# A change to a kernel

A Trainium2 kernel in raw Bass. Each change is traced through the code before it is run; then its result is given, and at the end why.

## The inputs

From the reference program:

~~~python
kernel_name = 'mk_seq_postln_d1_jaxref_r8_3568e0'
~~~

The reference program's inputs, by name, type and shape:

~~~text
L0_attn_x: float32 [2, 1024, 128]
L0_attn_Wq: float32 [128, 128]
L0_attn_bq: float32 [128]
L0_attn_Wk: float32 [128, 128]
L0_attn_bk: float32 [128]
L0_attn_Wv: float32 [128, 128]
L0_attn_bv: float32 [128]
L0_attn_Wo: float32 [128, 128]
L0_attn_bo: float32 [128]
L0_attn_Wpk: float32 [128, 128]
L0_attn_bpk: float32 [128]
L0_attn_Wpq: float32 [128, 128]
L0_attn_bpq: float32 [128]
L0_attn_rel_emb: float32 [128, 128]
L0_ffn_W1: float32 [8, 128, 256]
L0_ffn_b1: float32 [8, 256]
L0_ffn_W3: float32 [8, 128, 256]
L0_ffn_b3: float32 [8, 256]
L0_ffn_W2: float32 [8, 256, 128]
L0_ffn_b2: float32 [8, 128]
L0_ffn_Wg: float32 [128, 8]
L0_ffn_bg: float32 [8]
L0_ffn_Wf: float32 [128, 128]
L0_ffn_bf: float32 [128]
~~~

## The kernel

This version passes the check below. Parts that the changes do not touch are left out, as marked.

~~~python
import concourse.bass as bass
from concourse import mybir
from contextlib import ExitStack
F32 = mybir.dt.float32
BF16 = mybir.dt.bfloat16
F32R = mybir.dt.float32r
ALU = mybir.AluOpType
ACT = mybir.ActivationFunctionType
AX_X = mybir.AxisListType.X
B, T, D = 2, 1024, 128
H, DK = 16, 8
P = 128
NT = T // P
UNITS = B * H
S = 128
HALF = S // 2
ROWS = 48
NEAR = 3 * P
# ... lines 19 to 36 left out
def load_parts(sp, scratch, u, order, dst, done):
    if order is Q_ORDER:
        for r0, reps, part in ((0, 3, 0), (24, 2, 1), (40, 1, 2)):
            sp.dma_start(dst[r0:r0 + 8 * reps], bass.AP(scratch, (u * 3 + part) * DK * T,
                                                        [[0, reps], [T, DK], [1, T]])).then_inc(done, 16)
    else:
        for r0, parts in ((0, 3), (24, 2), (40, 1)):
            sides = [[0, 2]] if len(dst.shape) == 3 else []
            sp.dma_start(dst[r0:r0 + 8 * parts], bass.AP(scratch, u * 3 * DK * T,
                                                         [[T, parts * DK]] + sides + [[1, T]])).then_inc(done, 16)
def prologue(nc, a, scr, keep):
    ctx = ExitStack()
    with ctx:
# ... lines 50 to 76 left out
        ps = [ctx.enter_context(nc.psum_tensor(f"pp{i}", [P, QH], F32)) for i in range(8)]
# ... lines 78 to 91 left out
        def table_rows(queue, which, order, done):
            for r, part in enumerate(order):
                src = bass.AP(scr["tab"], part * P * 2 * S + which * S, [[2 * S, DK], [DK * 2 * S, H], [1, S]])
                queue.dma_start(keep["tab"][8 * r:8 * r + 8, which, :, :], src).then_inc(done, 16)
        @block.sync
        def _(sp):
# ... lines 98 to 106 left out
            sp.dma_start(bass.AP(scr["ring"], S, [[2 * S, P], [P * 2 * S, 4 * NT], [1, S]]),
                         zeros[:].unsqueeze(1).to_broadcast([P, 4 * NT, S])).then_inc(stored, 16)
            def store_chunk(c):
                which, b = CHUNKS[c]
                sp.wait_ge(split, c + 1)
                if which == 2:
                    sp.dma_start(scr["far"][:], farparts).then_inc(keep["far_stored"], 16)
                    return
                for part in range(3):
                    dst = bass.AP(scr[("qparts", "kparts")[which]], (b * H * 3 + part) * DK * T,
# ... lines 117 to 121 left out
            for part in range(3):
                sp.dma_start(scr["tab"][part], posparts[:, part, :]).then_inc(tab_out, 16)
# ... lines 124 to 127 left out
            load_parts(sp, scr["qparts"], 0, Q_ORDER, keep["rawq"][0], keep["raw_in"][0])
            load_parts(sp, scr["kparts"], 0, K_ORDER, keep["rawk"][0], keep["raw_in"][0])
# ... lines 130 to 139 left out
        def _(pool):
# ... lines 141 to 165 left out
            for half, bound in ((0, HALF), (1, HALF + S)):
                m = keep["pmask"][half * HALF:(half + 1) * HALF, :]
                nc.gpsimd.affine_select(out=m, in_=m, compare_op=ALU.is_ge, fill=0.0,
                                        base=bound - 1 - half * HALF, pattern=[[-1, S]],
# ... lines 170 to 178 left out
        def _(pe):
# ... lines 180 to 194 left out
            for g in range(2):
                o = bank()
                for i in range(4):
                    src = rel_sb[:] if g == 1 and i >= 2 else w_sb[:, 4 * g + i, :]
                    perm = turn[:] if g == 1 and i == 3 else keep["ident"][:]
                    last = nc.tensor.transpose(o[:, i * P:(i + 1) * P], src, perm)
# ... lines 201 to 299 left out
        def _(v):
# ... lines 301 to 305 left out
            def rest_parts(src, rem, out, done):
                step(nc.vector.tensor_tensor(rem, src, out[0], ALU.subtract))
# ... lines 308 to 311 left out
                if c >= 3:
                    v.wait_ge(split, c - 2)
                nc.vector.tensor_tensor(rest[:, c % 3, :], chunk_src(*CHUNKS[c]), chunk_part(*CHUNKS[c], 0),
                                        ALU.subtract).then_inc(rest_done, 1)
            def third(c):
                v.wait_ge(rest_done, c + 1)
                v.wait_ge(second_part, c + 1)
                nc.vector.tensor_tensor(chunk_part(*CHUNKS[c], 2), rest[:, c % 3, :], chunk_part(*CHUNKS[c], 1),
                                        ALU.subtract).then_inc(split, 1)
            rest_of(0)
            rest_of(1)
            v.wait_ge(copied, POS + 1)
            v.wait_ge(masks, 4)
            nc.vector.tensor_scalar(posrel[:, 0:S], pos[:, 0, :], pos[:, 0, 0:1], None, ALU.subtract)
            nc.vector.tensor_scalar(posrel[:, S:S + 1], pos[:, 1, 1:2], pos[:, 1, 0:1], None, ALU.subtract)
            step(nc.vector.tensor_scalar(posrel[:, S + 1:2 * S], pos[:, 1, 1:S], pos[:, 1, 0:1], None, ALU.subtract))
            for which, col, at in ((0, 0, 0), (0, S - 1, H), (1, 0, 0), (1, 1, H)):
                last = nc.vector.tensor_scalar(ends[:, which, at:at + H], hmask[:], pos[:, which, col:col + 1],
                                               None, ALU.mult)
            last.then_inc(ends_set, 1)
            third(0)
            step(nc.vector.tensor_copy(posparts[:, 0, :], posrel[:]))
            rest_parts(posrel[:], posrest[:], [posparts[:, i, :] for i in range(3)], pos_split)
            third(1)
            rest_of(2)
            rest_of(3)
            third(2)
            rest_of(4)
            third(3)
            third(4)
            v.wait_ge(brow_in, 32)
            for g in range(4):
                v.wait_ge(pe_bank, V_AT + g + 1)
                nc.vector.tensor_tensor(keep["v"][:, 4 * g:4 * g + 4, :],
                                        ps[(V_AT + g) % 8][:].rearrange("p (t d) -> p t d", d=D),
                                        bv_row[:].unsqueeze(1).to_broadcast([P, 4, D]), ALU.add).then_inc(v_done, 1)
def attention(nc, a, scr, keep):
    ctx = ExitStack()
    with ctx:
        def sb(name, shape, dt=F32):
            return ctx.enter_context(nc.sbuf_tensor(name, shape, dt))
        def sem(name):
            return ctx.enter_context(nc.semaphore(name))
        ident, identb = keep["ident"], keep["identb"]
        tab = keep["tab"]
        qst, kst = ([keep[n][:, i] for i in range(4)] for n in ("qst", "kst"))
        rawq, rawk = keep["rawq"], keep["rawk"]
        vst = [sb(f"vst{i}", [P, NT, 32]) for i in range(2)]
        raw = [sb(f"raw{i}", [P, 2, NT, S]) for i in range(2)]
        fix = sb("fix", [P, NT, S])
        skew = [sb(f"skew{i}", [P, 2, NT, NEAR]) for i in range(2)]
        near = [sb(f"near{i}", [P, NT, NEAR]) for i in range(2)]
        probs = keep["probs"]
        st = sb("st", [P, NT, 3])
        mx = sb("mx", [P, NT])
        mparts = sb("mparts", [P, 2, NT], BF16)
        mrow = sb("mrow", [2 * NT, P], BF16)
        pvs = [sb(f"pvs{i}", [P, QH]) for i in range(2)]
        m_hat = sb("m_hat", [P, NT])
        csum = sb("csum", [P, NT, DK + 1])
        crec = sb("crec", [P, NT])
        nat = [ctx.enter_context(nc.psum_tensor(f"nat{i}", [P, T], F32)) for i in range(2)]
        tps = [ctx.enter_context(nc.psum_tensor(f"tps{i}", [P, QH], F32)) for i in range(2)]
        pv = ctx.enter_context(nc.psum_tensor("pv", [P, QH], F32))
        misc = ctx.enter_context(nc.psum_tensor("misc", [P, QH], F32))
        misc_b = misc[:].bitcast(BF16)
        zeroed = sem("zeroed")
        raw_in = keep["raw_in"]
        unit_in = [sem(f"unit_in{i}") for i in range(4)]
        v_zero, v_ones, v_set = sem("v_zero"), sem("v_ones"), sem("v_set")
        raw_done, raw_copied = sem("raw_done"), sem("raw_copied")
        fix_done, rel_done, fix_early, rel_early = (sem(n) for n in ("fix_done", "rel_done", "fix_early", "rel_early"))
        skew_out = [sem(f"skew_out{i}") for i in range(2)]
        skew_in = [sem(f"skew_in{i}") for i in range(2)]
        nat_done, near_done, far_done = sem("nat_done"), sem("near_done"), sem("far_done")
        m_step, m_done, mT_done, m_copied, m_rows = (sem(n) for n in ("m_step", "m_done", "mT_done", "m_copied", "m_rows"))
        xb_done = sem("xb_done")
        m_hat_done, sub_done = sem("m_hat_done"), sem("sub_done")
        t_done, exp_done = sem("t_done"), sem("exp_done")
        pv_done, pv_copied = sem("pv_done"), sem("pv_copied")
# ... lines 392 to 397 stand in the diff
            lo, hi = near_cols(t)
            return [(i + 1, c0, c1) for i, (c0, c1) in enumerate(((0, lo), (hi, T))) if c1 > c0]
        FAR = [sum(len(far_pieces(t)) for t in range(n)) for n in range(NT + 1)]
        def slots():
            return range(-SLOTS_BEFORE, UNITS + SLOTS_AFTER)
        def unit(u):
            return 0 <= u < UNITS
        def rel_count(u, kind):
            return 2 * (u - 1) + kind + 1
        def t_tiles(s, t):
            u, i = (s - 1, t - 3) if t >= 3 else (s - 2, t + 5)
            return (u, (2 * i, 2 * i + 1)) if unit(u) else (u, ())
        PV_AT = {5: (1, 0), 7: (1, 1), 1: (2, 2), 3: (2, 3)}
        FIN_AT = 4
        MT_AT = 1
        RAW_AT = {2: 0, 3: 1, 5: 2, 6: 3}
        EARLY = SLOTS_BEFORE
        SUB_AT = {0: (0, 1), 1: (2, 3), 2: (4, 5), 3: (6, 7)}
        block = ctx.enter_context(nc.Block())
        @block.sync
        def _(sp):
            sp.wait_ge(keep["parts_stored"][0], 16 * 6)
            for s in slots():
                u = s + 2
                if u == H:
                    sp.wait_ge(keep["parts_stored"][1], 16 * 6)
                if unit(u) and u > 0:
                    i = u % 2
                    if u >= 2:
                        sp.wait_ge(raw_done, 4 * (u - 1))
                    load_parts(sp, scr["qparts"], u, Q_ORDER, rawq[i], raw_in[i])
                    load_parts(sp, scr["kparts"], u, K_ORDER, rawk[i], raw_in[i])
                u = s + 1
                if u == 0:
                    sp.wait_ge(keep["far_stored"], 16)
                if unit(u):
                    i = u % 4
                    if u >= 4:
                        sp.wait_ge(t_done, 16 * (u - 3))
                    done = unit_in[i]
                    load_parts(sp, scr["qparts"], u, Q_ORDER, qst[i], done)
                    load_parts(sp, scr["kparts"], u, K_ORDER, kst[i], done)
                    for kind, dst in enumerate((qst[i][A_L:A_L + 3], qst[i][A_R:A_R + 3], kst[i][B_L:B_L + 3, 0],
                                                kst[i][B_R:B_R + 3, 1])):
                        row = ((u // H) * 4 + kind) * H + u % H
                        sp.dma_start(dst, bass.AP(scr["far"], row * 3 * T, [[T, 3], [1, T]])).then_inc(done, 16)
                u = s + 1
                if unit(u):
# ... lines 446 to 452 stand in the diff
                        else:
                            sp.wait_ge(rel_done, rel_count(u, kind))
                        dst = bass.AP(scr["ring"], ring + kind * NT * P * 2 * S, [[2 * S, P], [P * 2 * S, NT], [1, S]])
                        sp.dma_start(dst, raw[i][:, kind, :, :]).then_inc(skew_out[kind], 16)
                    if u >= 2:
                        sp.wait_ge(near_done, NT * (u - 1))
# ... lines 459 to 473 stand in the diff
            for i in range(2):
                nc.gpsimd.memset(vst[i][:, :, DK:DK + 1], 1.0).then_inc(v_ones, 1)
            def set_v(u):
                if u >= 2:
                    pool.wait_ge(pv_done, 4 * (u - 1))
                else:
                    pool.wait_ge(v_ones, 2)
                b, h = u // H, u % H
                nc.gpsimd.tensor_copy(vst[u % 2][:, :, 0:DK], keep["v"][:, b * NT:(b + 1) * NT, h * DK:(h + 1) * DK])\
                    .then_inc(v_set, 1)
            for s in slots():
                u = s + 2
                if not unit(u):
                    if unit(s):
                        set_v(s)
                    if s == UNITS:
                        nc.gpsimd.tensor_tensor(keep["xb"][:], keep["xb"][:],
                                                keep["bo_row"][:].unsqueeze(1).to_broadcast([P, B * NT, D]),
                                                ALU.add).then_inc(xb_done, 1)
                    continue
                r = raw[u % 2]
                for kind in range(2):
                    if kind == 1 and unit(s):
                        set_v(s)
                    if u == 0:
                        continue
                    pool.wait_ge(raw_copied, 4 * u + 2 * kind + 2)
                    if rel_count(u, kind) >= 2:
                        pool.wait_ge(rel_done, rel_count(u, kind) - 1)
                    mask, col = ((keep["cmask"], S - 1), (keep["pmask"], 0))[kind]
                    for t in range(NT):
                        last = nc.gpsimd.tensor_scalar(fix[:, t, :], mask[:], r[:, kind, t, col:col + 1], 0.0,
                                                       ALU.mult, ALU.add)
                    last.then_inc(fix_done, 1)
                    pool.wait_ge(fix_done, rel_count(u, kind))
                    nc.gpsimd.tensor_tensor(r[:, kind], r[:, kind], fix[:], ALU.subtract).then_inc(rel_done, 1)
        @block.tensor
        def _(pe):
# ... lines 512 to 518 stand in the diff
                    if u == 0:
# ... lines 520 to 526 stand in the diff
                o, q, k = nat[t % 2], qst[u % 4], kst[u % 4]
                pk = skew[u % 2][:, 1]
                edge = min(t * P + HALF, T)
                started = set()
                for side, c0, c1 in ((0, 0, edge), (1, edge, T)):
                    for b0 in (0, QH):
                        l, r = max(c0, b0), min(c1, b0 + QH)
                        if r > l:
                            nc.tensor.matmul(o[:, l:r], q[0:BASE_ROWS, t * P:(t + 1) * P], k[0:BASE_ROWS, side, l:r],
                                             start=b0 not in started, stop=False, skip_group_check=True)
                            started.add(b0)
                for kt, p1, x0 in ((t - 1, P, 2 * P), (t, P, P), (t + 1, HALF, 0)):
                    if 0 <= kt < NT:
                        c = kt * P
                        last = nc.tensor.matmul(o[:, c:c + p1], pk[0:p1, kt, x0:x0 + P], ident[0:p1, 0:p1],
                                                start=False, stop=True, is_transpose=True, skip_group_check=True)
                last.then_inc(nat_done, 1)
            def transposed(u, n):
                kt, half = n // 2, n % 2
                g = 16 * u + n
                if g >= 2:
                    pe.wait_ge(exp_done, g - 1)
                elif g == 0:
                    pe.wait_ge(raw_copied, 4 * EARLY)
                pe.wait_ge(sub_done, NT * u + min(NT, kt + 2))
                o, q, k = tps[n % 2], qst[u % 4], kst[u % 4]
                G = near[u % 2]
                h0, h1 = half * QH, (half + 1) * QH
                first, last = True, None
                n0, n1 = max(h0, (kt - 1) * P), min(h1, kt * P + P + HALF)
                for side, c0, c1 in ((1, h0, min(h1, (kt - 1) * P)), (0, max(h0, kt * P + P + HALF), h1)):
                    if c1 > c0:
                        last = nc.tensor.matmul(o[:, c0 - h0:c1 - h0], k[0:T_ROWS, side, kt * P:(kt + 1) * P],
                                                q[0:T_ROWS, c0:c1], start=first, stop=False, skip_group_check=True)
                        first = False
                if n1 > n0:
                    for qt, p1, x0 in ((kt - 1, P, 2 * P), (kt, P, P), (kt + 1, HALF, 0)):
                        c = qt * P
                        if h0 <= c < h1 and 0 <= qt < NT:
                            last = nc.tensor.matmul(o[:, c - h0:c - h0 + p1], G[0:p1, qt, x0:x0 + P],
                                                    ident[0:p1, 0:p1], start=first, stop=True,
                                                    is_transpose=True, skip_group_check=True)
                            first = False
                last.then_inc(t_done, 1)
            for s in slots():
                for t in range(NT):
                    if unit(s):
                        natural(s, t)
                    if t == MT_AT and unit(s - 1):
                        u = s - 1
                        pe.wait_ge(m_done, u + 1)
                        if unit(s + 1):
                            pe.wait_ge(raw_copied, 4 * (s + 2))
                        elif unit(s - 3):
                            pe.wait_ge(fin_done, s - 2)
                        nc.tensor.transpose(misc_b[0:2 * NT, 0:P], mparts[:].rearrange("p a t -> p (a t)"), identb[:])\
                            .then_inc(mT_done, 1)
                    u, tiles = t_tiles(s, t)
                    if tiles and tiles[0] == 0:
                        pe.wait_ge(m_rows, 16 * (u + 1))
                    for n in tiles:
                        transposed(u, n)
                    if t in PV_AT:
                        lag, g = PV_AT[t]
                        u = s - lag
                        if unit(u):
                            pe.wait_ge(exp_done, 16 * u + 4 * g + 4)
                            if g == 0:
                                pe.wait_ge(v_set, u + 1)
                            if g == 0 and u >= 1:
                                pe.wait_ge(pv_copied, u)
                            for j in range(4):
                                last = nc.tensor.matmul(pv[32 * j:32 * j + 32, :], vst[u % 2][:, 2 * g + j // 2, :],
                                                        probs[:, 4 * g + j, :], start=g == 0, stop=g == 3)
                            last.then_inc(pv_done, 1)
                    if t == FIN_AT and unit(s - 2):
                        u = s - 2
                        pe.wait_ge(pv_copied, u + 1)
                        if unit(s + 2):
                            pe.wait_ge(raw_copied, 4 * (s + 2) + 2)
# ... lines 607 to 631 left out
                            last = nc.tensor.matmul(bank[:, i * P:(i + 1) * P], lhs, tab[:, kind, u % H, :],
                                                    start=True, stop=True)
                        last.then_inc(raw_done, 1)
        @block.scalar
        def _(act):
            for s in slots():
                for t in range(NT):
                    u, tiles = t_tiles(s, t)
                    for n in tiles:
                        g = 16 * u + n
                        act.wait_ge(t_done, g + 1)
                        if g == 0:
                            for b in range(B):
                                act.wait_ge(keep["parts_stored"][b], 16 * 6)
                            act.wait_ge(keep["far_stored"], 16)
                            act.wait_ge(keep["rows_in"], 16 * 3)
                        if u >= 1:
                            act.wait_ge(pv_done, 4 * (u - 1) + n // 4 + 1)
                        nc.scalar.activation(probs[:, n, :], tps[n % 2][:], ACT.Exp, scale=SCALE).then_inc(exp_done, 1)
                    if t == MT_AT and unit(s - 1):
                        u = s - 1
                        act.wait_ge(mT_done, u + 1)
                        if u >= 1:
                            act.wait_ge(m_rows, 16 * u)
                        nc.scalar.activation(mrow[:], misc_b[0:2 * NT, 0:P], ACT.Copy).then_inc(m_copied, 1)
                        act.wait_ge(m_copied, u + 1)
                        act.dma_start(qst[u % 4][M_ROW:T_ROWS, :].rearrange("r (t c) -> r t c", c=P), mrow[:])\
                            .then_inc(m_rows, 16)
                    if t == 3 and unit(s - 2):
                        u = s - 2
                        act.wait_ge(pv_done, 4 * u + 4)
                        if u >= 2:
                            act.wait_ge(finT_done, u - 1)
                        nc.scalar.activation(pvs[u % 2][:], pv[:], ACT.Copy).then_inc(pv_copied, 1)
                    if t in RAW_AT and unit(s + 2):
                        u, r = s + 2, RAW_AT[t]
                        kind, half = r // 2, r % 2
                        act.wait_ge(raw_done, 4 * u + r + 1)
                        if u >= 2:
                            act.wait_ge(skew_out[kind], 16 * (u - 1))
                        bank = (misc, tps[0], tps[1], pv)[r] if u < EARLY else misc
                        nc.scalar.activation(raw[u % 2][:, kind, 4 * half:4 * half + 4, :].rearrange("p t s -> p (t s)"),
                                             bank[:], ACT.Copy).then_inc(raw_copied, 1)
        @block.vector
        def _(v):
            nc.vector.memset(st[:], LOW).then_inc(m_step, 1)
            v.wait_ge(m_step, 1)
            steps = [1]
            for kind, (mask, col) in enumerate(((keep["cmask"], S - 1), (keep["pmask"], 0))):
                v.wait_ge(raw_copied, 2 * kind + 2)
                if kind == 1:
                    v.wait_ge(rel_early, 1)
                r, tmp = raw[0], near[1][:, :, 0:S]
                for t in range(NT):
                    last = nc.vector.tensor_scalar(tmp[:, t, :], mask[:], r[:, kind, t, col:col + 1], None, ALU.mult)
                last.then_inc(fix_early, 1)
                v.wait_ge(fix_early, kind + 1)
                nc.vector.tensor_tensor(r[:, kind], r[:, kind], tmp, ALU.subtract).then_inc(rel_early, 1)
            v.wait_ge(rel_early, 2)
            def m_wait(ins):
                steps[0] += 1
                ins.then_inc(m_step, 1)
                v.wait_ge(m_step, steps[0])
            def finish(u):
                v.wait_ge(finT_done, u + 1)
                nc.vector.tensor_reduce(csum[:].rearrange("p (h t) n -> p h t n", h=2),
                                        misc[:].rearrange("p (t r h n) -> p h t n r", t=4, r=2, h=2)[:, :, :, 0:DK + 1, :],
                                        AX_X, ALU.add).then_inc(fin_step, 1)
                v.wait_ge(fin_step, 2 * u + 1)
                nc.vector.reciprocal(crec[:], csum[:, :, DK]).then_inc(fin_step, 1)
                v.wait_ge(fin_step, 2 * u + 2)
                b, h = u // H, u % H
                nc.vector.tensor_tensor(keep["ctx"][:, b * NT:(b + 1) * NT, h * DK:(h + 1) * DK],
                                        csum[:, :, 0:DK], crec[:].unsqueeze(2).to_broadcast([P, NT, DK]),
                                        ALU.mult).then_inc(fin_done, 1)
            for s in slots():
                for t in range(NT):
                    if unit(s):
                        u = s
                        v.wait_ge(nat_done, NT * u + t + 1)
# ... lines 712 to 718 stand in the diff
                        x0 = lo - (t - 1) * P
                        x1 = x0 + hi - lo
                        nc.vector.tensor_tensor_reduce(out=near[u % 2][:, t, x0:x1], in0=nat[t % 2][:, lo:hi],
                                                       in1=skew[u % 2][:, 0, t, x0:x1], scale=1.0, scalar=LOW,
                                                       op0=ALU.add, op1=ALU.max,
                                                       accum_out=st[:, t, 0:1]).then_inc(near_done, 1)
                        for piece, c0, c1 in far_pieces(t):
                            nc.vector.reduce_max(st[:, t, piece:piece + 1], nat[t % 2][:, c0:c1], AX_X)\
                                .then_inc(far_done, 1)
                    if t == FIN_AT and unit(s - 2):
                        finish(s - 2)
                    if t in SUB_AT and unit(s - 1):
                        u = s - 1
                        if t == 0:
                            v.wait_ge(m_hat_done, u + 1)
                        for i in SUB_AT[t]:
                            lo, hi = near_cols(i)
                            g = near[u % 2][:, i, lo - (i - 1) * P:hi - (i - 1) * P]
                            nc.vector.tensor_scalar(g, g, m_hat[:, i:i + 1], None, ALU.add).then_inc(sub_done, 1)
                if unit(s):
                    v.wait_ge(near_done, NT * (s + 1))
                    v.wait_ge(far_done, FAR[NT] * (s + 1))
                    m_wait(nc.vector.tensor_reduce(mx[:], st[:], AX_X, ALU.max))
                    if s >= 1:
                        v.wait_ge(mT_done, s)
                        v.wait_ge(m_done, s)
                    m_wait(nc.vector.tensor_scalar(mparts[:, 0, :], mx[:], -1.0, None, ALU.mult))
                    nc.vector.scalar_tensor_tensor(out=mparts[:, 1, :], in0=mx[:], scalar=-1.0, in1=mparts[:, 0, :],
                                                   op0=ALU.mult, op1=ALU.subtract).then_inc(m_done, 1)
                    v.wait_ge(m_done, s + 1)
                    nc.vector.tensor_tensor(m_hat[:], mparts[:, 0, :], mparts[:, 1, :], ALU.add).then_inc(m_hat_done, 1)
def ffn(nc, a, keep, out):
    ctx = ExitStack()
    NTOK = B * NT
    GROUPS = NTOK // 4
    GATE = 5
    FIRST_DOWN = GATE + 8
    HS = FIRST_DOWN + 2
    with ctx:
        def sb(name, shape, dt=F32):
            return ctx.enter_context(nc.sbuf_tensor(name, shape, dt))
        def sem(name):
            return ctx.enter_context(nc.semaphore(name))
        ident = keep["ident"]
        w1 = sb("w1", [P, NE, HID])
        w3 = sb("w3", [P, NE, HID])
        w1_hi, w3_hi, w1_lo, w3_lo = (sb(n, [P, NE, HID], F32R) for n in ("w1_hi", "w3_hi", "w1_lo", "w3_lo"))
        x_hi, x_lo = (sb(n, [P, NTOK, P], F32R) for n in ("x_hi", "x_lo"))
        w2 = sb("w2", [P, NE, 2, D])
        b1 = sb("b1", [P, NE, 2])
        b3 = sb("b3", [P, NE, 2])
        wg = sb("wg", [P, NE])
        bg = sb("bg", [P, NE])
        wf = sb("wf", [P, D])
        bf = sb("bf", [P, D])
        b2rep = sb("b2rep", [P, D])
        tile_mask = sb("tile_mask", [P, NTOK])
        later = sb("later", [P, NE, NE])
        b2diag = sb("b2diag", [P, NTOK, D])
        xT = sb("xT2", [P, NTOK, P])
        y = sb("y", [P, NTOK, D])
        x1 = sb("x1", [P, NTOK, D])
        stats = sb("stats", [P, NTOK, 6])
        mv = sb("mv", [P, NTOK, 2])
        rstd = sb("rstd", [P, NTOK])
        logit = sb("logit", [P, NTOK, NE])
        gmax = sb("gmax", [P, NTOK])
        gate = sb("gate", [P, NTOK, NE])
        beats = sb("beats", [P, NTOK, NE, NE])
        ties = sb("ties", [P, NTOK, NE, NE])
        rank = sb("rank", [P, NTOK, NE])
        gw = sb("gw", [P, NTOK, NE])
        gwT = sb("gwT", [P, P])
        acc = keep["v"]
        h3b = [sb(f"h3b{i}", [P, QH]) for i in range(2)]
        hg = [sb(f"hg{i}", [P, QH]) for i in range(2)]
        hs = [keep["probs"][:, i] for i in range(HS)]
        epsc = sb("epsc", [P, 1])
        warm = sb("warm", [P, 1])
        ps = [ctx.enter_context(nc.psum_tensor(f"pf{i}", [P, QH], F32)) for i in range(8)]
        UP = 5
# ... lines 800 to 885 left out
        def _(pe):
            def transposes(g, src, bank, done):
                for i in range(4):
                    last = nc.tensor.transpose(ps[bank][:, i * P:(i + 1) * P], src[:, 4 * g + i, :], ident[:])
# ... lines 890 to 932 left out
            for n, (g, e, c) in enumerate(units):
# ... lines 934 to 940 left out
                for j, w_h, w_l in ((2 * n, w3_hi, w3_lo), (2 * n + 1, w1_hi, w1_lo)):
# ... lines 942 to 946 left out
                    o, cols = ps[j % UP], slice(c * P, (c + 1) * P)
                    nc.tensor.matmul(o[:], w_h[:, e, cols], x_h, start=True, stop=False)
                    nc.tensor.matmul(o[:], w_l[:, e, cols], x_h, start=False, stop=False)
                    if n == 0:
                        pe.wait_ge(x_lo_first, 1)
                    nc.tensor.matmul(o[:], w_h[:, e, cols], x_l, start=False, stop=True).then_inc(up, 1)
# ... lines 953 to 1186 left out
def build(nc, a, out):
    scr = {
        "qparts": nc.dram_tensor("qparts", [UNITS, 3, DK, T], BF16, kind="Internal"),
        "kparts": nc.dram_tensor("kparts", [UNITS, 3, DK, T], BF16, kind="Internal"),
        "far": nc.dram_tensor("far_rows", [P, 3, T], BF16, kind="Internal"),
        "tab": nc.dram_tensor("pos_parts", [3, P, 2 * S], BF16, kind="Internal"),
        "ring": nc.dram_tensor("skew_ring", [2, 2, NT * P, 2 * S], F32, kind="Internal"),
    }
    ctx = ExitStack()
    with ctx:
# ... lines 1197 to 1205 left out
        with stacks:
            keep["tab"] = stacks.enter_context(nc.sbuf_tensor("tab", [ROWS, 2, H, S], BF16))
# ... lines 1208 to 1215 left out
            prologue(nc, a, scr, keep)
            attention(nc, a, scr, keep)
# ... lines 1218 to 1231 left out
~~~

## The check

Each version is built for the chip and then run in the instruction-level simulator with its race detector on. The run must end, and the outputs must be finite and agree with the reference within bounds. A version can fail by a data race, a semaphore race, a deadlock, NaN or inf, wrong values, a read of memory that it has not written, or a refusal by the build. The simulator fills memory that was never written with NaN and refuses most reads of bytes that still belong to an earlier tile.

## Change 1, to the kernel above

~~~diff
--- before.py
+++ after.py
@@ -392,6 +392,7 @@
         finT_done, fin_step, fin_done = sem("finT_done"), sem("fin_step"), sem("fin_done")
         LOADS = 3 + 3 + 2 + 2
         RAW_LOADS = 6
+        SKEW_LOADS = 4
         def near_cols(t):
             return max(0, (t - 1) * P), min(T, (t + 2) * P)
         def far_pieces(t):
@@ -446,7 +447,7 @@
                     i = u % 2
                     ring = i * 2 * NT * P * 2 * S
                     if u >= 2:
-                        sp.wait_ge(skew_in[i], 32 * (u // 2))
+                        sp.wait_ge(skew_in[i], SKEW_LOADS * 16 * (u // 2))
                     for kind in range(2):
                         if u == 0:
                             sp.wait_ge(rel_early, kind + 1)
@@ -459,15 +460,18 @@
                         sp.wait_ge(nat_done, NT * (u - 1))
                     for kind in range(2):
                         sp.wait_ge(skew_out[kind], 16 * (u + 1))
-                        src = bass.AP(scr["ring"], ring + kind * NT * P * 2 * S,
-                                      [[2 * S - 1, P], [P * 2 * S, NT], [1, 2 * S]])
-                        sp.dma_start(skew[i][:, kind, :, HALF:HALF + 2 * S], src).then_inc(skew_in[i], 16)
+                        for p0 in (0, HALF):
+                            src = bass.AP(scr["ring"], ring + kind * NT * P * 2 * S + p0 * (2 * S - 1) + p0,
+                                          [[2 * S - 1, HALF], [P * 2 * S, NT], [1, S + HALF]])
+                            sp.dma_start(skew[i][p0:p0 + HALF, kind, :, HALF + p0:2 * HALF + p0 + S], src)\
+                                .then_inc(skew_in[i], 16)
         @block.gpsimd
         def _(pool):
             for i in range(2):
-                for c in (0, NEAR - HALF):
-                    nc.gpsimd.memset(skew[i][:, :, :, c:c + HALF].rearrange("p a t c -> p (a t) c"), 0.0)\
-                        .then_inc(zeroed, 1)
+                for p0, cols in ((0, ((0, HALF), (2 * S, NEAR))), (HALF, ((0, S), (2 * S + HALF, NEAR)))):
+                    for c0, c1 in cols:
+                        nc.gpsimd.memset(skew[i][p0:p0 + HALF, :, :, c0:c1].rearrange("p a t c -> p (a t) c"), 0.0)\
+                            .then_inc(zeroed, 1)
             for i in range(2):
                 nc.gpsimd.memset(vst[i][:], 0.0).then_inc(v_zero, 1)
             pool.wait_ge(v_zero, 2)
@@ -512,7 +516,7 @@
             def natural(u, t):
                 n = NT * u + t
                 if n == 0:
-                    pe.wait_ge(zeroed, 4)
+                    pe.wait_ge(zeroed, 8)
                     pe.wait_ge(keep["rows_in"], 16 * 3)
                 if t == 0:
                     pe.wait_ge(unit_in[u % 4], 16 * LOADS * (u // 4 + 1))
@@ -520,7 +524,7 @@
                         for _ in range(WARM_UP):
                             nc.tensor.matmul(nat[0][:, 0:2 * S], identb[:], keep["cmask"][:].bitcast(BF16),
                                              start=True, stop=True)
-                    pe.wait_ge(skew_in[u % 2], 32 * (u // 2 + 1))
+                    pe.wait_ge(skew_in[u % 2], SKEW_LOADS * 16 * (u // 2 + 1))
                 if n >= 2:
                     pe.wait_ge(near_done, n - 1)
                     pe.wait_ge(far_done, FAR[NT] * ((n - 2) // NT) + FAR[(n - 2) % NT + 1])
@@ -712,7 +716,7 @@
                         if t in (0, NT // 2) and u >= 2:
                             v.wait_ge(t_done, 16 * (u - 2) + (10 if t == 0 else 16))
                         if t == 0 and u == 0:
-                            v.wait_ge(zeroed, 4)
+                            v.wait_ge(zeroed, 8)
                         if t == 0 and u >= 1:
                             v.wait_ge(m_step, steps[0])
                         lo, hi = near_cols(t)
~~~

### Trace

1. Hunks in order.
- New constant `SKEW_LOADS = 4`.
- Sync wait before the ring store: `skew_in[i]` target goes from `32 * (u // 2)` to `64 * (u // 2)`.
- Ring-to-`skew[i]` load: one DMA per kind (128 partitions, 256 columns, landing at 64:320) becomes two per kind (64 partitions, 192 columns each), with new source offsets.
- GpSimd memsets of `skew[i]`: two full-partition memsets per buffer become four half-partition ones, so `zeroed` ends at 8.
- PE wait `zeroed` 4 becomes 8.
- PE wait `skew_in[u % 2]` becomes `64 * (u // 2 + 1)`.
- Vector wait `zeroed` 4 becomes 8.

2. Old mapping. S = 128, HALF = 64, NEAR = 384. With base = ring + kind·NT·P·256, partition p, tile t and element j read address base + 255p + t·P·256 + j, for j in 0..255, and land at column 64 + j. Ring row p starts at 256p, so the address is offset j − p within row p. Columns 0:128 of a row hold `raw` data and columns 128:256 hold the zeros stored in the prologue.
- For j < p the offset is negative and falls in row p−1 at column 256 + j − p ≥ 129, which is zero.
- For p ≤ j < p + 128 the element is data, so data lands at columns 64 + p to 192 + p.
- For j ≥ p + 128 the element is zero.

3. New mapping, p0 = 0. Partitions 0..63, j in 0..191, address base + 255p + j, destination columns `HALF + p0 : 2*HALF + p0 + S` = 64:256, width 192, matching `[1, S + HALF]`. The column is 64 + j as before. The data band for p = 63 ends at column 254, inside the window. The dropped columns 256:320 had j ≥ 192 > p + 128, so they were zeros.

4. New mapping, p0 = 64. Partition p = 64 + q, address base + 64·255 + 64 + 255q + j' = base + 255p + (64 + j'). Destination columns are 128:320, so the column is 128 + j' = 64 + (64 + j'). With j = 64 + j' in 64..255 this is the old mapping exactly.
- p = 64: data at j = 64..191, columns 128..255.
- p = 127: data at j = 127..254, columns 191..318.
- The dropped j in 0..63 satisfy j < p, so they were zeros from the previous row.

The values in `skew` agree with the old ones provided the dropped columns are zeroed.

5. Bounds. The largest address is for i = 1, kind = 1, t = 7, p = 127, j = 255: 255·127 + 255 = 32640, below P·256 = 32768. The new reads are a subset of the old ones, and each stays inside its tile block.

6. Memset coverage. Is any column left unwritten?
- p0 = 0: memsets cover 0:64 and 256:384, the DMA covers 64:256. The union is 0:384.
- p0 = 64: memsets cover 0:128 and 320:384 (2S + HALF = 320), the DMA covers 128:320. The union is again 0:384.

The PE reads `pk[0:p1, kt, x0:x0 + P]` with x0 in 0, 128, 256, and the vector engine reads `skew[u % 2][:, 0, t, x0:x1]`. Both find every byte written, and no later write touches the zeroed columns.

7. Memset against DMA. The sync queue does not wait on `zeroed`, so the first skew load may run alongside the memsets. Do they share bytes? For partitions 0..63 the DMA writes 64:256 against memsets at 0:64 and 256:384. For partitions 64..127 it writes 128:320 against 0:128 and 320:384. The ranges are disjoint in both halves, and the four memsets of one buffer are disjoint from each other, so no order is needed among these writes.

8. Operand legality. The memsets start at partition 0 or 64 with 64 partitions, in SBUF, on GpSimd. `keep["pmask"][half * HALF:(half + 1) * HALF, :]` shows that a GpSimd operand starting at partition 64 builds. The rearrange `(a t)` merges a (step NT·NEAR) with t (step NEAR), which is a uniform step of 384 over 16 counts, unaffected by the column slice. The DMA source is [64, 8, 192] and the destination [64, 8, 192], fp32 on both sides, with partitions in dim 0. Descriptors number 64·8 = 512 per DMA, far under the per-engine limit.

9. `zeroed`. The count is 2 buffers × 2 halves × 2 ranges = 8 increments, all from one engine. Both printed waits now ask for 8, the full total, so they pass only when every memset has completed. The neighbours on GpSimd are the `vst` memsets on `v_zero`, which touch other tensors.

10. `skew_in[i]` counts. Each unit issues 2 kinds × 2 halves = 4 DMAs at 16 each, giving 64 per unit on `skew_in[u % 2]`.
- u = 0: PE waits `skew_in[0]` ≥ 64. u = 1: `skew_in[1]` ≥ 64.
- u = 2: sync waits `skew_in[0]` ≥ 64 before overwriting ring slot 0; PE waits ≥ 128.
- u = 15: sync waits `skew_in[1]` ≥ 448, PE waits ≥ 512.
- u = 31: sync waits `skew_in[1]` ≥ 64·15 = 960, PE waits ≥ 1024, and 16 odd units give 1024.

Every target is reachable, so no deadlock arises. As for magnitude, `unit_in` already reaches 16·10·8 = 1280, above 1024.

11. Can a wait be met by different increments? The Trainium skill, "DMA: Bandwidth & Descriptors", warns that DMAs in flight on one semaphore can fill each other's count, so only a full total proves that all data landed. For unit u+2, the sync queue waits `skew_in[i]` ≥ 64·((u+2)//2), the full total up to unit u, before issuing anything on that semaphore. It also waits `sp.wait_ge(nat_done, NT * (u - 1))` for the new unit, which means the PE has finished `natural` for unit u and has therefore already passed its own `skew_in` wait. Each wait target thus equals the total of everything issued at that point.

12. Readers and overwrite. The vector engine reads `skew` kind 0 after `v.wait_ge(nat_done, NT * u + t + 1)`. That increment follows the PE's wait for all four loads of unit u, so the order carries through. Overwriting `skew[i]` for unit u ≥ 2 is held by `near_done` ≥ NT·(u−1) and `nat_done` ≥ NT·(u−1), which precede all four DMAs. Both halves of a kind follow `sp.wait_ge(skew_out[kind], 16 * (u + 1))`, so the ring data of that kind has landed. The negative offsets at t = 0 reach only zero columns of the same block, since p = 0 starts at offset 0. The two halves write different partitions.

13. Weighing. The mapping is the same, coverage is complete, the writes are disjoint and the counts match, so no fault was found. The riskiest new access is the p0 = 64 load into columns 128:320, unordered with the memsets. It is closed by the ranges `(0, S)` and `(2 * S + HALF, NEAR)` and by the `+ p0` in its source offset. The forecast is a pass.

Verdict before the run: it passes the check (chance of passing: 93 in 100).

### Result

The version failed with a data race.

~~~text
RaceCondition: Serialization hazard (Pool instruction with Q7 core 0 writing SBUF partitions 64-79 then Pool instruction with Q7 core 4 writing SBUF partitions 64-79): the earlier instruction is Pool instruction #40 and engine Pool is only synchronized with Pool instructions through #32 when the current instruction issues; two Q7 cores both reading, or both writing, the same 16 SBUF partitions at the same time can corrupt data and hang the Pool engine (seen on trn2 hardware). Make the Pool engine wait for the earlier instruction's completion before it issues the current one.
Earlier instruction:
I-1363 :  PL Memset out=[dt.float32@skew1_set+393536:[[6144, 64], [384, 16], [1, 64]]] mode=Const constant=0  update:S[zeroed]++1
Current instruction:
I-1364 :  PL Memset out=[dt.float32@vst0_set:[[256, 128], [1, 256]]] mode=Const constant=0  update:S[v_zero]++1
~~~

## Trying a fix

The message pairs two Pool memsets. I-1363, instruction #40, writes `skew1` from offset 393536 = 64 · 6144 + 320: the eighth memset, `p0 = HALF`, columns 320:384. I-1364 writes `vst0` on 128 partitions. Q7 cores count from the operand's start partition, so partitions 64-79 belong to core 0 in the first and core 4 in the second. Pool is synchronized only through #32, just before the eight skew memsets #33 to #40. The new `skew[i][p0:p0 + HALF, ...]` line set this off; the full-partition memsets used the same cores as `vst`. Different tensors do not help. Pool must see all eight completions before the first `vst` memset. Among the eight, each partition keeps its core, so one wait on `zeroed` at that boundary suffices and keeps the split.

~~~diff
--- before.py
+++ after.py
@@ -473,4 +473,5 @@
                         nc.gpsimd.memset(skew[i][p0:p0 + HALF, :, :, c0:c1].rearrange("p a t c -> p (a t) c"), 0.0)\
                             .then_inc(zeroed, 1)
+            pool.wait_ge(zeroed, 8)
             for i in range(2):
                 nc.gpsimd.memset(vst[i][:], 0.0).then_inc(v_zero, 1)
~~~

All eight increments of `zeroed` come from memsets already issued on Pool, so the wait is reachable and covers #33 to #40 for both `vst` memsets and every later Pool instruction. No count or allocation changes. The printed instructions after it start at partition 0 with 128 partitions and share one core mapping. What remains is a fault hidden behind this stop, such as in the halved loads; their ranges, offsets and totals of 64 agree, so a pass is likely. Chance of passing: 94 in 100.

The patched version passed the check.

The pass confirms that a Pool wait for all eight `zeroed` increments before the first `vst` memset is enough for the check; the patched version was not run on a chip. It cures the fault and keeps all of the change. The try's "must see all eight completions" says too much: only the four skew memsets that start at partition 64 conflict with `vst`. All eight count on `zeroed` and the last is one of those four, so 8 is the least count on it that covers them. It gives up the overlap of the `vst` memsets with the skew memsets still in flight. That the eight are #33 to #40 is counted back from the last one, as the lines before them are left out.

## Why change 1 failed

The rule comes from the message: two Pool instructions in flight may not have different Q7 cores both reading, or both writing, the same 16 SBUF partitions, whichever tensors they use. Here both write. The cores are counted from the operand's start partition. Before the change the skew and `vst` memsets all started at partition 0, so each partition kept one core and no wait was needed. The message reports corruption and hangs on trn2; this kernel on a chip is not run.

The trace in hindsight. Step 9 reached the pair and dismissed it: "The neighbours on GpSimd are the `vst` memsets on `v_zero`, which touch other tensors." It assumed that Pool instructions conflict only through shared bytes. The first Pool wait in the printed lines of this block, `pool.wait_ge(v_zero, 2)`, stands after both; the patched version adds one between them.

Step 8 took the `keep["pmask"]` slice as proof that a start at partition 64 "builds". That is true of legality but says nothing of ordering. The waits around that prologue slice are left out; the synchronization that the message reports likely covers it.

Step 7's "no order is needed among these writes" rests on the same byte-only test, though its result holds for the writes it names. Steps 2 to 6 and 10 recount correctly. Step 13's "the writes are disjoint" repeats the test, and its riskiest access, the `p0 = 64` load, is not the one reported.

To carry over. When a change makes neighbouring GpSimd instructions start at different partitions, count the cores of each from its operand's start and compare them over the shared partitions, up to a wait on that engine for the earlier instruction's completion. The checker flags two Q7 cores both reading, or both writing, the same 16 partitions, even in different tensors.
